# A change to a kernel

A Trainium2 kernel in raw Bass. Each change is traced through the code before it is run; then its result is given, and at the end why.

## The inputs

The reference program's inputs, by name, type and shape:

~~~text
x: float32 [4, 512, 128]
ctx_1024: float32 [4, 32, 128]
L0_xattn_wq: float32 [128, 128]
L0_xattn_bq: float32 [128]
L0_xattn_wk: float32 [128, 128]
L0_xattn_bk: float32 [128]
L0_xattn_wv: float32 [128, 128]
L0_xattn_bv: float32 [128]
L0_xattn_wo: float32 [128, 128]
L0_xattn_bo: float32 [128]
L0_ffn_Wr: float32 [128, 8]
L0_ffn_br: float32 [8]
L0_ffn_W_up: float32 [4, 128, 341]
L0_ffn_b_up: float32 [4, 341]
L0_ffn_W_down: float32 [8, 341, 128]
L0_ffn_b_down: float32 [8, 128]
L1_xattn_Wq: float32 [128, 128]
L1_xattn_Wkv: float32 [256, 128]
L1_xattn_Wout: float32 [128, 128]
L1_ffn_W1: float32 [8, 512, 128]
L1_ffn_b1: float32 [8, 512]
L1_ffn_W2: float32 [8, 128, 512]
L1_ffn_b2: float32 [8, 128]
~~~

## The kernel

This version passes the check below. Parts that the changes do not touch are left out, as marked.

~~~python
from contextlib import ExitStack
import numpy as np
import concourse.bass as bass
from concourse import mybir
B, SEQ, D = 4, 512, 128
KV = 32
P = 128
N_TOK = B * SEQ
TILES = N_TOK // P
TPB = SEQ // P
HEADS = (16, 8)
EXPERTS, GROUPS = 8, 4
CAP = N_TOK // EXPERTS
HALVES = CAP // P
F = int(D * 4 * (2.0 / 3.0))
FT = (F + P - 1) // P
BIAS_ROW = 96
F_LAST = BIAS_ROW
GEMMS, INTER = 8, 512
OT = INTER // P
TPG = TILES // GEMMS
BITS = 3
STEPS = 10
UPPER_STEPS = 4
FIRST_WIDE = 10
CANDS = (1 << BITS) - 1
ROW = D + EXPERTS
SLOT_B = 16
BELOW = (SLOT_B - 1) / 2
ROUND = 1.5 * 2.0 ** 27
EPS = 1e-5
WARM0 = 6, 4
KEEP_RAMP = 8
Y_BUFFERS = 3
SPARSE = EXPERTS - 2
DENSE_GROUP = SPARSE // 2
Y_OF = (0, 1, 2, 0, 1, 2)
DENSE_UPS = B * FT
WHILE_LN = 3
DENSE_EARLY = 7
PARTS = 2
PER = SPARSE // PARTS
PART_ROWS = SLOT_B * PER
LN_EXP = "natural_log_exp_and_others"
F32, F32R = mybir.dt.float32, mybir.dt.float32r
BF16, F16 = mybir.dt.bfloat16, mybir.dt.float16
I16, I32, U32 = mybir.dt.int16, mybir.dt.int32, mybir.dt.uint32
ALU = mybir.AluOpType
ACT = mybir.ActivationFunctionType
X_AXIS = mybir.AxisListType.X
def columns(**widths):
    at, out = 0, {}
    for name, width in widths.items():
        out[name] = (at, at + width)
        at += width
    return out, at
C32, C32_W = columns(ident=P, head0=16, head1=8, four0=4, four1=4, bv=P, ones=P, vmask0=P, vmask1=P, expert=PART_ROWS, crow=8)
CSUM, CSUM_W = columns(sum0=P, sum1=2 * 32, spread0=4 * P, spread1=4 * P)
CSM, CSM_W = columns(tri=P, ones=P, neg0=4 * P, neg1=2 * P)
C16, C16_W = columns(iota_a=PART_ROWS, iota_b=PART_ROWS, token=TILES * PART_ROWS, place=8 * P)
FIRST_W = C32["vmask0"][0]
W_Q, W_QS, W_K, W_KS, W_V, W_O = range(6)
class Chain:
    def __init__(self, engine, semaphore):
        self.engine, self.semaphore, self.count = engine, semaphore, 0
    def step(self, instruction):
        instruction.then_inc(self.semaphore, 1)
        self.count += 1
    def settle(self):
        self.engine.wait_ge(self.semaphore, self.count)
def build(nc, ins, out):
    with ExitStack() as ctx:
        def sb(name, shape, dt=F32):
            return ctx.enter_context(nc.sbuf_tensor(name, shape, dt))
        def sem(name):
            return ctx.enter_context(nc.semaphore(name))
        bank = [ctx.enter_context(nc.psum_tensor(f"bank{i}", [P, 512], F32)) for i in range(8)]
        TX = bank[0]
        ring = bank[1:4]
        score_bank = bank[4:6]
        ctx_bank, sum_bank = bank[6], bank[7]
        q1_bank = ctx_bank, sum_bank
        last_ctx, last_sum = ring[0], ring[1]
        w21_bank = TX, ring[2]
        fin_bank = ring[2], ctx_bank, score_bank[0], ring[0]
        dense_ring = bank[0], bank[1], bank[6], bank[7]
        dense_bank = (bank[3], bank[4], bank[0], bank[1]), (bank[7], bank[2], bank[0], bank[1])
        dispatch = nc.dram_tensor("dispatch_rows", [N_TOK, ROW], F32).ap()
        y = [nc.dram_tensor(f"y{i}", [N_TOK, D], F32).ap() for i in range(Y_BUFFERS)]
        c32 = sb("c32", [P, C32_W])
        csm = sb("csm", [P, CSM_W], F16)
        ident_bf = sb("ident_bf", [P, P], BF16)
        c16 = sb("c16", [P, C16_W], F16)
        kbits = sb("kbits", [P, STEPS * 8], I32)
        csum = sb("csum", [P, CSUM_W])
        def k32(name):
            return c32[:, C32[name][0]:C32[name][1]]
        def ksm(name):
            return csm[:, CSM[name][0]:CSM[name][1]]
        def ksum(name):
            return csum[:, CSUM[name][0]:CSUM[name][1]]
        def k16(name):
            return c16[:, C16[name][0]:C16[name][1]]
        w_att = [sb(f"w_att{a}", [P, 6, D]) for a in range(2)]
        b_col = sb("b_col", [P, 4])
# ... lines 106 to 109 left out
        wr = sb("wr", [P, 32])
        br = sb("br", [P, TILES * EXPERTS])
        w_up = sb("w_up", [P, GROUPS, FT, P])
        b_up = sb("b_up", [P, GROUPS, FT])
# ... lines 114 to 118 left out
        w21 = sb("w21", [P, GEMMS, D])
# ... lines 120 to 183 left out
        def mid(b, f):
            if f == FT - 1:
                return mid_last[b][:, :]
            home = (x_add, mid_one)[f]
            return home[:, TPB * b:TPB * (b + 1), :].rearrange("p j t -> p (j t)")
# ... lines 189 to 192 left out
        def y_last(b):
            if b == B - 1:
                return x_add[:, TPB * b:TPB * (b + 1), :]
            return w_up[:, :, :, :].rearrange("p g f d -> p (g f) d")[:, TPB * b:TPB * (b + 1), :]
# ... lines 197 to 199 left out
        load = {n: sem(f"load_{n}") for n in (
            "x0", "x1", "x2", "x3", "c32", "c32_first", "csm", "late", "kbits", "w_att0", "att1", "b_row",
            "rope0", "csum", "ctx", "router", "experts", "ffn1")}
# ... lines 203 to 247 left out
        att = [Attention(0), Attention(1)]
# ... lines 249 to 263 left out
        down_psum, expert_ready = sem("down_psum"), sem("expert_ready")
        added = [sem(f"added{i}") for i in range(Y_BUFFERS)]
        y_whole = sem("y_whole")
        y_half = [sem(f"y_half{i}") for i in range(2)]
        y_loaded = [sem(f"y_loaded{b}") for b in range(B)]
# ... lines 269 to 271 left out
        w21_psum, w21_ready = sem("w21_psum"), sem("w21_ready")
# ... lines 273 to 276 left out
        def counted_parts(s):
            cut = TILES // 2 if s < UPPER_STEPS else FIRST_WIDE
            return slice(0, cut), slice(cut, TILES)
        def tok(ap):
            return ap.rearrange("(p t) d -> p t d", t=TILES)
        def wait_tokens_early(engine, n, b, j=TPB - 1):
            on_dve = 1 + n // 2
            if b < on_dve:
                engine.wait_ge(xn_dve[n], TPB * b + j + 1)
            else:
                engine.wait_ge(xn_pool[n], b + 1 - on_dve)
        def wait_tokens_late(engine, n, b, j=TPB - 1):
            if b == B - 1:
                engine.wait_ge(xn_dve[n], j + 1)
            else:
                engine.wait_ge(xn_pool[n], b + 1)
        block = ctx.enter_context(nc.Block())
        @block.sync
        def _(sp):
            def get(dst, src, name):
                sp.dma_start(dst, src).then_inc(load[name], 16)
            def get_x(b):
                get(x_in[:, TPB * b:TPB * (b + 1), :], ins["x"][:, TPB * b:TPB * (b + 1), :], f"x{b}")
# ... lines 300 to 330 left out
            def wait_added(i):
                sp.wait_ge(added[i], 16 * HALVES * Y_OF.count(i))
            wait_added(0)
            sp.dma_start(y_back[0], tok(y[0])).then_inc(y_whole, 16)
            sp.wait_ge(expert_ready, HALVES * SPARSE)
            wait_added(1)
            for i in range(2):
                span = slice(TILES // 2 * i, TILES // 2 * (i + 1))
                sp.dma_start(y_back[1][:, span, :], tok(y[1])[:, span, :]).then_inc(y_half[i], 16)
            sp.wait_ge(dense_psum, 2 * B)
            sp.wait_ge(up_psum, SPARSE)
            wait_added(2)
            for b in range(B):
                span = slice(TPB * b, TPB * (b + 1))
                sp.dma_start(y_last(b), tok(y[2])[:, span, :]).then_inc(y_loaded[b], 16)
            for b in range(B):
                if b < 2:
# ... lines 348 to 352 left out
        def pe_transpose_context(pe, L):
            pe.wait_ge(load["ctx"], 16)
            pe.wait_ge(load["c32_first"], 16)
            nc.tensor.transpose(score_bank[0][:, 0:P], ctx_rows[:, :], k32("ident")).then_inc(L.ctx_psum, 1)
        def pe_project_keys(pe, L):
            W = w_att[L.a]
            pe.wait_ge(load["w_att0" if L.a == 0 else "att1"], 16 * (1 + L.a))
            pe.wait_ge(att[0].ctx_t_ready, 1)
            keys = ctx_t[:, :, 0, :]
            nc.tensor.matmul(L.k_bank[:, 0:P], W[:, W_K, :], keys, start=True, stop=True)
            nc.tensor.matmul(L.k_bank[:, P:2 * P], W[:, W_KS, :], keys, start=True, stop=True).then_inc(L.k_psum, 1)
        def pe_project_values(pe, L):
            for b in range(B):
                last = nc.tensor.matmul(L.v_bank[:, b * P:(b + 1) * P], ctx_t[:, b, :, :], w_att[L.a][:, W_V, :],
                                        start=True, stop=L.a == 1)
                if L.a == 0:
                    last = nc.tensor.matmul(L.v_bank[:, b * P:(b + 1) * P], k32("ones"), k32("bv"),
                                            start=False, stop=True)
            last.then_inc(L.v_psum, 1)
        def dve_rotate_keys(dve, chain, L):
# ... lines 373 to 375 left out
            ks = L.k_bank[:, P:2 * P].rearrange("p (b k) -> p b k", b=B)
            dve.wait_ge(load["rope0" if L.a == 0 else "att1"], 32)
            dve.wait_ge(L.k_psum, 1)
            if L.a == 0:
# ... lines 380 to 386 left out
        def dve_first_keys(dve, L):
            dve.wait_ge(load["c32_first"], 16)
            dve.wait_ge(L.k_rot_ready, 1)
            spread_keys(nc.vector, L, 0).then_inc(L.k_bd_dve, 1)
        def dve_values(dve, L):
            dve.wait_ge(load["c32"], 16)
            dve.wait_ge(L.v_psum, 1)
            vp = L.v_bank[:, :].rearrange("p (b e) -> p b e", b=B)
            mask = k32(f"vmask{L.a}")[:, None, :].to_broadcast([P, B, D])
            nc.vector.tensor_tensor(v_bd[:, :, :], vp, mask, ALU.mult).then_inc(L.v_bd_ready, 1)
        def four_heads(engine, L):
            o = k_bd[:, :, :].rearrange("p b (h k) -> p b h k", h=4)
            return engine.tensor_tensor(o, k_rot[:, :, None, :].to_broadcast([P, B, 4, KV]),
                                        k32(f"four{L.a}")[:, None, :, None].to_broadcast([P, B, 4, KV]), ALU.mult)
        def spread_keys(engine, L, b):
            o = k_bdr[:, b, 0:L.heads * KV].rearrange("p (h k) -> p h k", h=L.heads)
            return engine.tensor_tensor(o, k_rot[:, b:b + 1, :].to_broadcast([P, L.heads, KV]),
                                        k32(f"head{L.a}")[:, :, None].to_broadcast([P, L.heads, KV]), ALU.mult)
        def pe_transpose_tokens(pe, n, b, dst):
            for j in range(TPB):
                (wait_tokens_late if n % 2 else wait_tokens_early)(pe, n, b, j)
                last = nc.tensor.transpose(dst[:, j * P:(j + 1) * P], xn[:, TPB * b + j, :], k32("ident"))
            last.then_inc(xn_psum[n], 1)
        def use_max(L, b):
            return 2 if b == 0 else (2 + L.hg) * b
        def use_q(L, b):
            return 0 if b == 0 else (2 + L.hg) * (b - 1) + L.hg
        def ring_uses(L):
            return use_max(L, B - 1) + L.hg
        def pe_fill(pe, L, u):
            if u >= 3:
                pe.wait_ge(L.ring_read, u - 2)
            return ring[u % 3]
        def pe_project_q(pe, L, n, b):
            pe.wait_ge(xn_t_ready[n], b + 1)
            for i in range(2):
                q_product(L, b, i, pe_fill(pe, L, use_q(L, b) + i)).then_inc(L.ring_filled, 1)
        def q_product(L, b, i, dst):
            rhs = xn_t[:, TPB * b:TPB * (b + 1), :].rearrange("p j t -> p (j t)")
            return nc.tensor.matmul(dst[:, :], w_att[L.a][:, (W_Q, W_QS)[i], :], rhs, start=True, stop=True)
        def pe_project_q1(pe, L, n, i):
            pe.wait_ge(xn_t_ready[n], 2)
            if L.a == 1 and i == 0:
                pe.wait_ge(c21_copied, 2)
            q_product(L, 1, i, q1_bank[i]).then_inc(L.q1_psum, 1)
        def pe_max_scores(pe, L, b, i):
            width = L.heads * KV
            per = 512 // width
            dst = pe_fill(pe, L, use_max(L, b) + i)
            pe.wait_ge(L.qr_ready, b + 1)
            for k in range(per):
                j = i * per + k
                last = nc.tensor.matmul(dst[:, k * width:(k + 1) * width], q_tr[b % 2][:, j * P:(j + 1) * P],
                                        k_bdr[:, b, 0:width], start=True, stop=True)
            last.then_inc(L.ring_filled, 1)
        def pe_transpose_maxima(pe, L, n, b):
            rows_m = 2 * L.heads
            if b == B - 1:
                pe.wait_ge(xn_t_ready[n + 1], 1)
            pe.wait_ge(L.m_ready, b + 1)
            mt = TX[:, :].bitcast(BF16)
            for j in range(TPB):
                last = nc.tensor.transpose(mt[0:rows_m, j * P:(j + 1) * P], m_hl[b % 2][:, j, 0:rows_m], ident_bf[:, :])
            last.then_inc(L.m_psum, 1)
        def pe_scores(pe, L, b, g):
            v = L.hg * b + g
            if g == 0:
                pe.wait_ge(L.q_ready, b + 1)
                if L.a == 0 and b == 0:
                    pe.wait_ge(L.k_bd_pool, 1)
            if v >= 2:
                pe.wait_ge(L.probs_ready, v - 1)
            rows_g = slice(g * L.cols, (g + 1) * L.cols)
            nc.tensor.matmul(score_bank[v % 2][:, :], k_bd[rows_g, b, :], q_t[b % 2][rows_g, :],
                             start=True, stop=False)
        def pe_subtract_maxima(pe, L, b, g):
            if g == 0:
                pe.wait_ge(L.m_t_ready, b + 1)
            nc.tensor.matmul(score_bank[(L.hg * b + g) % 2][:, :], ksm(f"neg{L.a}")[:, g * P:(g + 1) * P], m_t[b % 2][:, :],
                             start=False, stop=True).then_inc(L.scores_ready, 1)
        def pe_spread(pe, L, b):
            dst = last_sum if b == B - 1 else sum_bank
            pe.wait_ge(L.recip_ready, b + 1)
            for c in range(4):
                last = nc.tensor.matmul(dst[:, c * P:(c + 1) * P], ksum(f"spread{L.a}")[:, c * P:(c + 1) * P],
                                        recip_few[:, :], start=True, stop=True)
            last.then_inc(L.spread_psum, 1)
        def act_spread(act, L, b):
            act.wait_ge(L.spread_psum, b + 1)
            if b >= 1:
                act.wait_ge(L.att_ready, b)
            nc.scalar.activation(recip[:, :], (last_sum if b == B - 1 else sum_bank)[:, :],
                                 ACT.Copy).then_inc(L.spread_ready, 1)
        def pe_values(pe, L, b):
            last_batch = b == B - 1
            if last_batch:
                pe.wait_ge(L.ring_read, ring_uses(L))
            for summing in (False, True):
# ... lines 485 to 492 left out
                if summing:
                    pe.wait_ge(load["csum"], 16)
                    for g in range(L.hg):
                        for c in range(4):
# ... lines 497 to 501 left out
                for g in range(L.hg):
                    pe.wait_ge(L.probs_ready, L.hg * b + g + 1)
                    last = nc.tensor.matmul(dst[g * L.cols:(g + 1) * L.cols, :], v_bd[:, b, g * L.cols:(g + 1) * L.cols],
                                            probs[(L.hg * b + g) % 4][:, :], start=True, stop=True)
                last.then_inc(L.ctx_ready, 1)
        def pe_project_out(pe, L, b):
            pe.wait_ge(L.att_ready, b + 1)
            if b == B - 1:
                pe.wait_ge(L.resid_done, b)
            for j in range(TPB):
                last = nc.tensor.matmul(sum_bank[:, j * P:(j + 1) * P], att_t[b % 2][:, j * P:(j + 1) * P],
                                        w_att[L.a][:, W_O, :], start=True, stop=True)
            last.then_inc(L.out_psum, 1)
        def keep_clock(n, dst):
            for _ in range(n):
                nc.tensor.matmul(dst[:, :], ksm("ones"), ksm("neg0"), start=True, stop=True)
        def pe_attention(pe, L, n, aside, ramp=None):
            def keys_ready(b):
                if L.a == 0 and b == 0:
                    pe.wait_ge(L.k_bd_dve, 1)
                else:
                    pe.wait_ge(L.k_bd_pool, b + 1 if L.a == 0 else b + 2)
            pe_transpose_tokens(pe, n, 0, TX)
            if L.a == 0:
                pe_project_keys(pe, L)
            pe_project_q(pe, L, n, 0)
            if L.a == 0:
                pe_project_values(pe, L)
            if L.a == 1:
                pe_transpose_tokens(pe, n, 1, sum_bank)
                ramp()
            keys_ready(0)
            for i in range(L.hg):
                pe_max_scores(pe, L, 0, i)
            for g in range(2):
                pe_scores(pe, L, 0, g)
            if L.a == 0:
                pe_transpose_tokens(pe, n, 1, sum_bank)
            pe.wait_ge(load["csm"], 16)
            pe.wait_ge(ident_ready, 1)
            pe.wait_ge(L.v_bd_ready, 1)
            for b in range(B):
                pe_transpose_maxima(pe, L, n, b)
                if b == 0:
                    pe_project_q1(pe, L, n, 0)
                    for g in range(2):
                        pe_subtract_maxima(pe, L, 0, g)
                    pe_project_q1(pe, L, n, 1)
                    for g in range(2, L.hg):
                        pe_scores(pe, L, 0, g)
                    for g in range(2, L.hg):
                        pe_subtract_maxima(pe, L, 0, g)
                    if L.a == 1:
                        keep_clock(KEEP_RAMP, TX)
                    pe_transpose_tokens(pe, n, 2, TX)
                    keys_ready(1)
                    for g in range(L.hg):
# ... lines 559 to 594 left out
        def act_tokens(act, n, b, src):
            act.wait_ge(xn_psum[n], b + 1)
            nc.scalar.activation(xn_t[:, TPB * b:TPB * (b + 1), :].rearrange("p j t -> p (j t)"), src[:, :],
                                 ACT.Copy).then_inc(xn_t_ready[n], 1)
        def act_attention(act, L, n, ramp=None):
            def tokens(b):
                act_tokens(act, n, b, sum_bank if b == 1 else TX)
            def rounded_q(b):
                act.wait_ge(L.q_ready, b + 1)
                nc.scalar.activation(q_tr[b % 2][:, :], q_t[b % 2][:, :], ACT.Copy).then_inc(L.qr_ready, 1)
            if L.a == 1:
                tokens(0)
                act_rough(act, n, 1)
            if L.a == 0:
                rounded_q(0)
                tokens(1)
            else:
                ramp(0)
                tokens(1)
                ramp(1)
                rounded_q(0)
                ramp(2)
                act_rough(act, n, 2)
            for b in range(B):
                rows_m = 2 * L.heads
                act.wait_ge(L.m_psum, b + 1)
                nc.scalar.activation(m_t[b % 2][0:rows_m, :], TX[:, :].bitcast(BF16)[0:rows_m, 0:SEQ],
                                     ACT.Copy).then_inc(L.m_t_ready, 1)
                if L.a == 0 and b == 0:
                    act_rough(act, n, 2)
                if 1 <= b < B - 1:
                    rounded_q(b + 1)
                for g in range(L.hg):
                    v = L.hg * b + g
                    act.wait_ge(L.scores_ready, v + 1)
                    if v >= 4:
                        act.wait_ge(L.sum_ready, (v - 4) // L.hg + 1)
                    nc.scalar.activation(probs[v % 4][:, :], score_bank[v % 2][:, :], ACT.Exp,
                                         scale=L.scale).then_inc(L.probs_ready, 1)
                    if v == 1:
                        rounded_q(1)
                    if g == 1 and b >= 1:
                        act_spread(act, L, b - 1)
                if b == 0:
                    act_rough(act, n, 3)
                if b + 2 < B:
                    tokens(b + 2)
                elif b == B - 2:
                    act_tokens(act, n + 1, 0, TX)
                if 1 <= b < B - 1:
                    act_rough(act, n + 1, b - 1)
            act_spread(act, L, B - 1)
            act_tokens(act, n + 1, 1, TX)
            act_rough(act, n + 1, B - 2)
# ... lines 649 to 682 left out
            def invert(b):
                dve.wait_ge(L.sum_ready, b + 1)
                nc.vector.reciprocal(recip_few[:, :], (last_sum if b == B - 1 else sum_bank)[:, 0:P]).then_inc(L.recip_ready, 1)
            def scale(b):
                dve.wait_ge(L.spread_ready, b + 1)
                nc.vector.tensor_tensor(att_t[b % 2][:, :], (last_ctx if b == B - 1 else ctx_bank)[:, :], recip[:, :],
                                        ALU.mult).then_inc(L.att_ready, 1)
            def residual(b):
                dve.wait_ge(L.out_psum, b + 1)
                if L.a == 0:
                    dve.wait_ge(bo_added, b + 1)
                span = slice(TPB * b, TPB * (b + 1))
                nc.vector.tensor_tensor(x_mid[:, span, :].rearrange("p j d -> p (j d)"), sum_bank[:, :],
                                        resid[:, span, :].rearrange("p j d -> p (j d)"),
                                        ALU.add).then_inc(L.resid_done, 1)
                dve.wait_ge(L.resid_done, b + 1)
                dve_moments(chain, n + 1, x_mid, b)
# ... lines 700 to 722 left out
        def dve_moments(chain, n, x, b):
            for t in range(TPB * b, TPB * (b + 1)):
                chain.step(nc.vector.bn_stats(stats[:, t, :], x[:, t, :]))
            chain.settle()
            for t in range(TPB * b, TPB * (b + 1)):
                last = nc.vector.bn_aggr(moments[:, t, :], stats[:, t, :])
            last.then_inc(moments_ready[n], 1)
        def rough_count(n, b):
            return B * n + b + 1
        def act_rough(act, n, b):
            span = slice(TPB * b, TPB * (b + 1))
            act.wait_ge(moments_ready[n], b + 1)
            nc.scalar.activation(ln_s[:, span], moments[:, span, 1], ACT.Ln, bias=eps[:, 0:1]).then_inc(log_ready, 1)
            act.wait_ge(log_ready, rough_count(n, b))
            nc.scalar.activation(rstd[:, span], ln_s[:, span], ACT.Exp, scale=-0.5).then_inc(rough_ready, 1)
        def dve_refine(dve, chain, n, b, batches=1):
            span = slice(TPB * b, TPB * (b + batches))
            r, a, v = rstd[:, span], ln_a[:, span], ln_v[:, span]
            dve.wait_ge(moments_ready[n], b + batches)
            chain.step(nc.vector.tensor_scalar(v, moments[:, span, 1], EPS, None, ALU.add))
            dve.wait_ge(rough_ready, rough_count(n, b + batches - 1))
            chain.step(nc.vector.scalar_tensor_tensor(a, r, -0.5, r, ALU.mult, ALU.mult))
            chain.settle()
            chain.step(nc.vector.tensor_tensor(a, a, v, ALU.mult))
            chain.settle()
            chain.step(nc.vector.scalar_tensor_tensor(r, a, 1.5, r, ALU.add, ALU.mult))
            chain.settle()
        def dve_normalise(x, n, t):
            nc.vector.tensor_scalar(xn[:, t, :], x[:, t, :], moments[:, t, 0:1], rstd[:, t:t + 1],
                                    ALU.subtract, ALU.mult).then_inc(xn_dve[n], 1)
# ... lines 753 to 767 left out
        def pool_centre(x, span):
            return nc.gpsimd.tensor_tensor(xn[:, span, :], x[:, span, :],
                                           moments[:, span, 0:1].to_broadcast([P, TPB, D]), ALU.subtract)
        def pool_normalise(pool, chain, x, n, b):
            pool_refine(pool, chain, n, b)
            if n == 1 or n == 3:
                pool.wait_ge(xn_psum[n - 1], b + 1)
            span = slice(TPB * b, TPB * (b + 1))
            chain.step(pool_centre(x, span))
            chain.settle()
            nc.gpsimd.tensor_tensor(xn[:, span, :], xn[:, span, :], rstd[:, span][:, :, None].to_broadcast([P, TPB, D]),
                                    ALU.mult).then_inc(xn_pool[n], 1)
        @block.gpsimd
        def _(pool):
            chain = Chain(pool, pool_step)
            P_ = nc.gpsimd
# ... lines 784 to 792 left out
            def keys(L):
                pool.wait_ge(L.k_rot_ready, 1)
                four_heads(P_, L).then_inc(L.k_bd_pool, 1)
                for b in range(B):
                    spread_keys(P_, L, b).then_inc(L.k_bd_pool, 1)
            pool.wait_ge(xn_dve[0], TPB)
            pool_normalise(pool, chain, x_in, 0, 1)
            pool.wait_ge(load["c32_first"], 16)
            pool.wait_ge(att[0].k_rot_ready, 1)
            four_heads(P_, att[0]).then_inc(att[0].k_bd_pool, 1)
            for b in range(1, B):
                if b > 1:
                    pool_normalise(pool, chain, x_in, 0, b)
                spread_keys(P_, att[0], b).then_inc(att[0].k_bd_pool, 1)
            pool.wait_ge(load["b_row"], 16)
            for b in range(B):
                P_.tensor_tensor(x_add[:, TPB * b:TPB * (b + 1), :], x_in[:, TPB * b:TPB * (b + 1), :],
                                 b_row[:, None, :].to_broadcast([P, TPB, D]), ALU.add).then_inc(bo_added, 1)
            for b in range(B - 1):
                pool_normalise(pool, chain, x_mid, 1, b)
            pool.wait_ge(att[0].scores_ready, B * att[0].hg)
            pool.wait_ge(xn_dve[1], TPB)
            keys(att[1])
            pool.wait_ge(att[0].out_psum, B)
            pool.wait_ge(att[1].k_bd_pool, 1 + B)
            for b in range(B):
                if b >= 1:
                    pool.wait_ge(mid_ones, b)
                P_.memset(mid(b, FT - 1)[BIAS_ROW:P, :], 1.0).then_inc(mid_ones, 1)
            def gather(e):
                if e == 0:
                    pool.wait_ge(dispatched[0], 16 * B)
                    pool.wait_ge(dispatched[1], 16)
                if e % PER == 0:
                    pool.wait_ge(ids_slots_ready, 2 * (e // PER) + 2)
                for h in range(HALVES):
                    c = h * EXPERTS + e
                    P_.indirect_dma_start(
                        rows[:, e * HALVES + h, :], None, dispatch,
                        bass.IndirectOffsetOnAxis(ap=slot_token[:, c:c + 1].bitcast(U32), axis=0)).then_inc(gathered[e], 16)
            def add(e):
                pool.wait_ge(expert_ready, HALVES * (e + 1))
                earlier = Y_OF[:e].count(Y_OF[e])
                first = earlier == 0
                if first:
                    pool.wait_ge(y_init, 16 * Y_BUFFERS)
                else:
                    pool.wait_ge(added[Y_OF[e]], 16 * HALVES * earlier)
                for h in range(HALVES):
                    c = h * EXPERTS + e
# ... lines 843 to 853 left out
            for b in range(2, B):
                span = slice(TPB * b, TPB * (b + 1))
                pool.wait_ge(y_loaded[b], 16)
                P_.tensor_tensor(x_in[:, span, :], x_in[:, span, :], y_last(b), ALU.add).then_inc(sum_pool, 1)
            for b in range(2, B):
                pool_normalise(pool, chain, x_in, 2, b)
            def add_bias(b):
                P_.tensor_tensor(x_add[:, TPB * b:TPB * (b + 1), :].rearrange("p (g t) d -> p g t d", t=TPG),
                                 x_mid[:, TPB * b:TPB * (b + 1), :].rearrange("p (g t) d -> p g t d", t=TPG),
                                 c21[:, 2 * b:2 * b + 2, :][:, :, None, :].to_broadcast([P, 2, TPG, D]),
                                 ALU.add).then_inc(x3c_ready, 1)
            def final(b):
                span = slice(TPB * b, TPB * (b + 1))
                pool.wait_ge(fin_copied, b + 1)
                pool.wait_ge(x3c_ready, b + 1)
                P_.tensor_tensor(xn[:, span, :], xn[:, span, :], x_add[:, span, :], ALU.add).then_inc(fin_pool, 1)
# ... lines 870 to 886 left out
        def _(act):
            def get(dst, src, name):
                act.dma_start(dst, src).then_inc(load[name], 16)
            probes = [0]
            def load_table(function):
                nc.scalar.activation(table_probe[:, probes[0]:probes[0] + 1], zero[:, 0:1], function)
                probes[0] += 1
            get(c32[:, 0:FIRST_W], ins["c32"][:, 0:FIRST_W], "c32_first")
            get(ctx_rows[:, :], ins["ctx"], "ctx")
            get(rope[0][:, :, :], ins["rope0"], "rope0")
            get(b_col[:, :], ins["b_col"], "rope0")
            act.wait_ge(zeroed, 1)
            nc.scalar.preload_act_table_set(LN_EXP)
            act_rough(act, 0, 0)
            act.wait_ge(att[0].ctx_psum, 1)
            nc.scalar.activation(
                ctx_t[:, :, :, :],
                score_bank[0][:, 0:P].rearrange("p (b k) -> p b k", b=B)[:, :, None, :].to_broadcast([P, B, 4, KV]),
                ACT.Copy).then_inc(att[0].ctx_t_ready, 1)
            act_tokens(act, 0, 0, TX)
            act_rough(act, 0, 1)
            nc.scalar.activation(ident_bf[:, :], k32("ident"), ACT.Copy).then_inc(ident_ready, 1)
            act_attention(act, att[0], 0)
            def combined(g):
                act.wait_ge(w21_psum, g + 1)
                nc.scalar.activation(w21[:, g, :], w21_bank[g % 2][:, 0:D], ACT.Copy).then_inc(w21_ready, 1)
            for g in range(WHILE_LN):
                combined(g)
            act_rough(act, 1, B - 1)
            act_tokens(act, 1, B - 2, ring[1])
            act_tokens(act, 1, B - 1, ring[0])
            act.wait_ge(logit_ready, 1)
            nc.scalar.activation(l_exp[:, :, :], logit[:, :, :], ACT.Exp).then_inc(l_exp_ready, 1)
            load_table(ACT.Silu)
            act.wait_ge(att[0].out_psum, B)
            for u in range(DENSE_UPS):
                b, f = u // FT, u % FT
                n = P if f < FT - 1 else F_LAST
                act.wait_ge(dense_up_psum, u + 1)
                nc.scalar.activation(mid(b, f)[0:n, :], dense_ring[u % 4][0:n, :], ACT.Silu,
                                     bias=b_up[0:n, DENSE_GROUP, f:f + 1]).then_inc(dense_mid, 1)
            def copy_rows(e):
                act.wait_ge(rows_psum, e + 1)
                if e >= 2:
                    act.wait_ge(up_psum, e - 1)
                nc.scalar.activation(rows_t[e % 2][:, :], bank[e % 2][:, 0:CAP], ACT.Copy).then_inc(rows_t_ready, 1)
            copy_rows(0)
            for e in range(SPARSE):
                if e + 1 < SPARSE:
                    copy_rows(e + 1)
                act.wait_ge(up_psum, e + 1)
                if e >= 2:
                    act.wait_ge(down_psum, e - 1)
                pair = bank[2 + 2 * (e % 2)], bank[3 + 2 * (e % 2)]
                for f in range(FT):
                    n = P if f < FT - 1 else F_LAST
# ... lines 943 to 946 left out
            for g in range(GEMMS):
                half = g // 4
                nc.scalar.activation(c_one[half][:, g % 4, :], bank[4][:, half * D:(half + 1) * D], ACT.Copy,
                                     scale=k32("crow")[:, g:g + 1]).then_inc(c_one_ready, 1)
            combined(WHILE_LN)
            act_rough(act, 2, 0)
            def ramp(step):
                if step == 0:
                    act.wait_ge(w21_psum, GEMMS)
                    nc.scalar.activation(w21[:, WHILE_LN + 1:GEMMS, :].rearrange("p g d -> p (g d)"), bank[5][:, :],
                                         ACT.Copy).then_inc(w21_ready, 1)
                else:
                    half = step - 1
                    act.wait_ge(cb_psum, half + 1)
                    nc.scalar.activation(c21[:, 4 * half:4 * half + 4, :].rearrange("p g d -> p (g d)"),
                                         (ring[2], ctx_bank)[half][:, :], ACT.Copy).then_inc(c21_copied, 1)
            act_attention(act, att[1], 2, ramp)
            for b in range(2):
                act.wait_ge(fin_psum, b + 1)
                nc.scalar.activation(xn[:, TPB * b:TPB * (b + 1), :].rearrange("p j d -> p (j d)"), fin_bank[b][:, :],
                                     ACT.Copy).then_inc(fin_copied, 1)
            for b, src in ((B - 2, TX), (B - 1, score_bank[1])):
                act_tokens(act, 3, b, src)
# ... lines 970 to 972 left out
        def _(dve):
            chain = Chain(dve, dve_step)
            V = nc.vector
            dve.wait_ge(load["x0"], 16)
            dve_moments(chain, 0, x_in, 0)
            dve_refine(dve, chain, 0, 0)
            for t in range(TPB):
                dve_normalise(x_in, 0, t)
            dve.wait_ge(load["x1"], 16)
            dve_moments(chain, 0, x_in, 1)
            dve_rotate_keys(dve, chain, att[0])
            def early0(step):
                if step == 0:
                    dve_first_keys(dve, att[0])
                elif step == 1:
                    dve_values(dve, att[0])
                else:
                    dve.wait_ge(load[f"x{step}"], 16)
                    dve_moments(chain, 0, x_in, step)
            dve_attention(dve, chain, att[0], 0, x_add, early0)
# ... lines 993 to 1008 left out
            dve.wait_ge(weight_ready, 1)
            dve.wait_ge(load["kbits"], 16)
            chain.step(V.tensor_copy(weight_hi[:, :, :], weight[:, :, :].bitcast(BF16)[:, :, 1:2 * EXPERTS:2]))
            between = {1: lambda: dve_values(dve, att[1])}
# ... lines 1013 to 1062 left out
            chain.settle()
            dve.wait_ge(load["late"], 32)
            digits = [k16(name).rearrange("p (a e) -> p a e", e=PER)[:, None, :, :].to_broadcast([P, TILES, SLOT_B, PER])
                      for name in ("iota_a", "iota_b")]
            token = k16("token").rearrange("p (t a e) -> p t a e", t=TILES, a=SLOT_B)
            def onehot(dst, i, part):
                return V.tensor_tensor(dst[part],
                                       pos_h[:, i, :, PER * part:PER * (part + 1)][:, :, None, :]
                                       .to_broadcast([P, TILES, SLOT_B, PER]), digits[i], ALU.is_equal)
            def numbers(part):
                V.tensor_tensor(onehot_b[part], onehot_b[part], token, ALU.mult).then_inc(onehot_ready, 1)
            def own(part):
                dve.wait_ge(ids_place_psum, 2 * part + 1)
                V.tensor_tensor(ids[:, part, :], bank[6 - part][0:PART_ROWS, 0:PART_ROWS], k32("expert")[0:PART_ROWS, :],
                                ALU.mult).then_inc(ids_slots_ready, 1)
            def slots(part):
                dve.wait_ge(ids_place_psum, 2 * part + 2)
                V.tensor_copy(slot_token[:, :].rearrange("p (h e) -> p h e", h=HALVES)[:, :, PER * part:PER * (part + 1)],
                              bank[7 - 5 * part][:, 0:HALVES * PER].rearrange("p (h e) -> p h e", h=HALVES)
                              ).then_inc(ids_slots_ready, 1)
# ... lines 1083 to 1096 left out
            def dense_sum(i, b, base):
                dve.wait_ge(dense_psum, B * i + b + 1)
                for j in range(TPB):
                    t = TPB * b + j
                    V.scalar_tensor_tensor(x_in[:, t, :], dense_bank[i][b][:, j * D:(j + 1) * D], dense_gate[:, t, i:i + 1],
                                           base[:, t, :], ALU.mult, ALU.add).then_inc(dense_added, 1)
            def scale_rows(e):
                dve.wait_ge(down_psum, e + 1)
                for h in range(HALVES):
                    V.tensor_scalar(expert_out[:, e, h, :], bank[6 + e % 2][:, h * D:(h + 1) * D],
                                    rows[:, e * HALVES + h, D + e:D + e + 1], None, ALU.mult).then_inc(expert_ready, 1)
            def add_back(i, ready, span):
                dve.wait_ge(ready, 16)
                chain.step(V.tensor_tensor(x_in[:, span, :], x_in[:, span, :], y_back[i][:, span, :], ALU.add))
# ... lines 1111 to 1127 left out
            def sum_up(b):
                span = slice(TPB * b, TPB * (b + 1))
                dve.wait_ge(y_loaded[b], 16)
                V.tensor_tensor(x_in[:, span, :], x_in[:, span, :], y_last(b), ALU.add).then_inc(x2_ready, 1)
                dve.wait_ge(x2_ready, b + 1)
                dve_moments(chain, 2, x_in, b)
# ... lines 1134 to 1141 left out
            def early2(step):
                if step in (1, 3):
                    b = 2 + step // 2
                    dve.wait_ge(sum_pool, b - 1)
                    dve_moments(chain, 2, x_in, b)
# ... lines 1147 to 1154 left out
                dve.wait_ge(fin_psum, b + 1)
                for j in range(TPB):
                    t = TPB * b + j
                    if b == B - 1 and j == TPB // 2:
                        dve.wait_ge(fin_psum, B + 1)
                    src = last_sum if b == B - 1 and j >= TPB // 2 else fin_bank[b]
                    V.scalar_tensor_tensor(xn[:, t, :], src[:, j * D:(j + 1) * D], rstd[:, t:t + 1],
                                           x_add[:, t, :], ALU.mult, ALU.add).then_inc(fin_ready, 1)
        @block.tensor
        def _(pe):
            def raise_clock(n):
                for _ in range(n):
                    nc.tensor.matmul(TX[:, 0:P], zero[:, :], zero[:, :], start=True, stop=True)
            pe.wait_ge(zeroed, 1)
            raise_clock(WARM0[0])
            pe_transpose_context(pe, att[0])
            raise_clock(WARM0[1])
            def combined(g):
                if g == 0:
                    pe.wait_ge(load["ffn1"], 48)
                    pe.wait_ge(xn_t_ready[1], 2)
                if 2 <= g <= WHILE_LN:
                    pe.wait_ge(w21_ready, g - 1)
                if g <= WHILE_LN:
                    dst = w21_bank[g % 2][:, 0:D]
                else:
                    dst = bank[5][:, (g - WHILE_LN - 1) * D:(g - WHILE_LN) * D]
                for k in range(OT):
                    last = nc.tensor.matmul(dst, w1[:, g, k, :], w2t[:, g, k, :], start=(k == 0), stop=(k == OT - 1))
                last.then_inc(w21_psum, 1)
            pe_attention(pe, att[0], 0, lambda: combined(0))
            for g in range(1, WHILE_LN):
                combined(g)
            def dense_up(u):
                b, f = u // FT, u % FT
                if u == 0:
                    pe.wait_ge(load["experts"], 48)
                if u >= 4:
                    pe.wait_ge(dense_mid, u - 3)
                nc.tensor.matmul(dense_ring[u % 4][:, :], w_up[:, DENSE_GROUP, f, :],
                                 xn_t[:, TPB * b:TPB * (b + 1), :].rearrange("p j t -> p (j t)"),
                                 start=True, stop=True).then_inc(dense_up_psum, 1)
            def dense_down(i, t):
                b, j = t // TPB, t % TPB
                pe.wait_ge(dense_mid, FT * (b + 1))
                if i == 0 and t == 0:
                    pe.wait_ge(mid_ones, B)
                    pe.wait_ge(att[1].v_bd_ready, 1)
                for f in range(FT):
                    last = nc.tensor.matmul(dense_bank[i][b][:, j * D:(j + 1) * D], mid(b, f)[:, j * P:(j + 1) * P],
                                            w_down[:, SPARSE + i, f, :], start=(f == 0), stop=(f == FT - 1))
                if j == TPB - 1:
                    last.then_inc(dense_psum, 1)
            def dense_down_batch(i, b):
                for t in range(TPB * b, TPB * (b + 1)):
                    dense_down(i, t)
            def route(b):
                pe.wait_ge(xn_t_ready[1], b + 1)
                for t in range(TPB * b, TPB * (b + 1)):
                    last = nc.tensor.matmul(bank[5][:, t * EXPERTS:(t + 1) * EXPERTS], xn_t[:, t, :], wr[:, 0:EXPERTS],
                                            start=False, stop=True, skip_group_check=True)
                return last
            pe.wait_ge(load["router"], 32)
            nc.tensor.matmul(bank[5][:, 0:TILES * EXPERTS], k32("ones"), br[:, :], start=True, stop=True,
                             skip_group_check=True)
            route(0)
            pe_transpose_tokens(pe, 1, B - 2, ring[1])
            route(1)
            pe_transpose_tokens(pe, 1, B - 1, ring[0])
            for b in range(B - 2, B):
                last = route(b)
            last.then_inc(router_psum, 1)
            pe_project_values(pe, att[1])
            dense_up(0)
            def bias_rows(half):
                for k in range(OT):
                    for q in range(4):
                        g = 4 * half + q
                        last = nc.tensor.matmul(bank[4][32 * q:32 * q + 32, half * D:(half + 1) * D], b1c[:, k, :],
                                                w2t[:, g, k, :], start=(k == 0), stop=(k == OT - 1),
                                                skip_group_check=True)
                last.then_inc(c_psum, 1)
            def bias_everywhere(half):
                pe.wait_ge(c_one_ready, 4 * (half + 1))
                nc.tensor.matmul((ring[2], ctx_bank)[half][:, :], k32("ones"),
                                 c_one[half].rearrange("p g d -> p (g d)"),
                                 start=True, stop=True).then_inc(cb_psum, 1)
            for s in range(STEPS):
                for t in range(TILES):
                    for i, part in enumerate(counted_parts(s)):
                        if t == part.start:
                            pe.wait_ge(above_ready, 2 * s + 1 + i)
                    last = nc.tensor.matmul(bank[2][:, 0:CANDS * EXPERTS], ksm("ones"), above[:, :, t, :],
                                            start=(t == 0), stop=(t == TILES - 1))
                last.then_inc(counted, 1)
                dense_up(s + 1)
                if STEPS - TPB <= s:
                    dense_down(0, s - (STEPS - TPB))
            pe.wait_ge(picks_ready, 2)
            pre = bank[5][:, 0:2 * (TILES + 1) * EXPERTS].rearrange("p (k t e) -> p k t e", k=2, t=TILES + 1)
            nc.tensor.matmul(pre, ksm("tri"), picks[:, :, :, :], start=True, stop=True)
            for t in range(TILES):
                last = nc.tensor.matmul(pre[:, :, t + 1:TILES + 1, :], ksm("ones"),
# ... lines 1258 to 1263 left out
            def slots_of(part):
                pe.wait_ge(onehot_ready, 2 * part + 2)
                if part == 0:
                    pe.wait_ge(dense_mid, DENSE_UPS)
                for t in range(TILES):
                    last = nc.tensor.matmul(bank[6 - part][0:PART_ROWS, 0:PART_ROWS], onehot_b[part][:, t, :, :],
                                            onehot_a[part][:, t, :, :], start=(t == 0), stop=(t == TILES - 1))
                last.then_inc(ids_place_psum, 1)
            def place(part):
                pe.wait_ge(ids_slots_ready, 2 * part + 1)
                by_a = ids[:, part, :].rearrange("p (h l e) -> p l h e", h=HALVES, l=8)
                dst = bank[7 - 5 * part][:, 0:HALVES * PER].rearrange("p (h e) -> p h e", h=HALVES)
                for l in range(8):
                    last = nc.tensor.matmul(dst, k16("place")[0:PART_ROWS, l * P:(l + 1) * P], by_a[:, l, :, :],
                                            start=(l == 0), stop=(l == 7))
                last.then_inc(ids_place_psum, 1)
# ... lines 1280 to 1288 left out
            def transpose_rows(e):
                pe.wait_ge(gathered[e], 16 * HALVES)
                if e < 2:
                    pe.wait_ge(dense_added, TPB * (3 + e))
                for h in range(HALVES):
                    last = nc.tensor.transpose(bank[e % 2][:, h * P:(h + 1) * P], rows[:, e * HALVES + h, 0:D],
                                               k32("ident"))
                last.then_inc(rows_psum, 1)
            def up(e):
                pe.wait_ge(rows_t_ready, e + 1)
                if e >= 2:
                    pe.wait_ge(hidden_ready, FT * (e - 1))
                else:
                    pe.wait_ge(dense_added, TPB * (1 + e))
                pair = bank[2 + 2 * (e % 2)], bank[3 + 2 * (e % 2)]
                for f in range(FT):
                    last = nc.tensor.matmul(pair[f // 2][:, (f % 2) * CAP:(f % 2 + 1) * CAP], w_up[:, e // 2, f, :],
                                            rows_t[e % 2][:, :], start=True, stop=True)
                last.then_inc(up_psum, 1)
            def down(e):
                if e >= 2:
                    pe.wait_ge(expert_ready, HALVES * (e - 1))
                pe.wait_ge(hidden_ready, FT * (e + 1))
                for h in range(HALVES):
                    for f in range(FT):
                        last = nc.tensor.matmul(bank[6 + e % 2][:, h * D:(h + 1) * D], hidden[e % 2][:, f, h * P:(h + 1) * P],
                                                w_down[:, e, f, :], start=(f == 0), stop=(f == FT - 1))
                last.then_inc(down_psum, 1)
            transpose_rows(0)
            up(0)
            transpose_rows(1)
            for e in range(SPARSE):
                if e + 1 < SPARSE:
                    up(e + 1)
                if e + 2 < SPARSE:
                    transpose_rows(e + 2)
                if e == 1:
                    pe.wait_ge(dense_added, TILES + TPB)
                if e == SPARSE - 1:
                    dense_down_batch(1, 1)
                down(e)
            for b in range(2, B):
                dense_down_batch(1, b)
            for half in range(2):
                bias_rows(half)
            for g in range(WHILE_LN, GEMMS):
                combined(g)
            def ramp():
                pe.wait_ge(w21_ready, WHILE_LN + 1)
                for half in range(2):
                    bias_everywhere(half)
                pe.wait_ge(w21_ready, WHILE_LN + 2)
                pe.wait_ge(c21_copied, 1)
            def combined_ffn(b):
                pe.wait_ge(xn_t_ready[3], b + 1)
                if b == 1:
                    pe.wait_ge(att[1].att_ready, B - 1)
                for j in range(TPB):
                    t = TPB * b + j
                    dst = last_sum if b == B - 1 and j >= TPB // 2 else fin_bank[b]
                    last = nc.tensor.matmul(dst[:, j * D:(j + 1) * D], xn_t[:, t, :], w21[:, t // TPG, :],
                                            start=True, stop=True)
                    if j == TPB - 1 or (b == B - 1 and j == TPB // 2 - 1):
                        last.then_inc(fin_psum, 1)
            pe_attention(pe, att[1], 2, lambda: combined_ffn(0), ramp)
            combined_ffn(1)
            pe_transpose_tokens(pe, 3, B - 2, TX)
            combined_ffn(B - 2)
            pe_transpose_tokens(pe, 3, B - 1, score_bank[1])
            combined_ffn(B - 1)
def _rope_table(heads, interleaved):
# ... lines 1360 to 1371 left out
def _swap(heads, interleaved):
    hd = D // heads
    c = np.arange(D)
    return c ^ 1 if interleaved else np.where(c % hd < hd // 2, c + hd // 2, c - hd // 2)
# ... lines 1376 to 1380 left out
    def put(dst, table, name, value):
        dst[:, table[name][0]:table[name][1]] = value
# ... lines 1383 to 1398 left out
    csm = np.zeros((P, CSM_W), np.float16)
# ... lines 1400 to 1417 left out
def kernel(**inputs):
# ... lines 1419 to 1421 left out
    c32, csum, csm, c16, kbits = _constants()
    c32[0, C32["bv"][0]:C32["bv"][1]] = g["L0_xattn_bv"]
    sw = [_swap(HEADS[0], True), _swap(HEADS[1], False)]
    def stack(ws):
        return np.ascontiguousarray(np.stack(ws, axis=1))
# ... lines 1427 to 1434 left out
    arrays = {
# ... lines 1436 to 1443 left out
        "br": np.pad(np.tile(g["L0_ffn_br"], TILES).reshape(1, TILES * EXPERTS), ((0, P - 1), (0, 0))),
# ... lines 1445 to 1455 left out
    for name, a in arrays.items():
        a = np.ascontiguousarray(a)
        feed[f"in_{name}"] = a
        ins[name] = nc.dram_tensor(f"in_{name}", a.shape, mybir.dt.from_np(a.dtype), kind="ExternalInput").ap()
    out = nc.dram_tensor("out", (P, TILES, D), F32, kind="ExternalOutput").ap()
# ... lines 1461 to 1464 left out
~~~

## The check

Each version is built for the chip and then run in the instruction-level simulator with its race detector on. The run must end, and the outputs must be finite and agree with the reference within bounds. A version can fail by a data race, a semaphore race, a deadlock, NaN or inf, wrong values, a read of memory that it has not written, or a refusal by the build. The simulator fills memory that was never written with NaN and refuses most reads of bytes that still belong to an earlier tile.

## Change 1, to the kernel above

~~~diff
--- before.py
+++ after.py
@@ -31,6 +31,9 @@
 EPS = 1e-5
 WARM0 = 6, 4
 KEEP_RAMP = 8
+KEEP_VALUES = 7
+KEEP_ROUTER = 2
+KEEP_BACK = 8, 8, 12
 Y_BUFFERS = 3
 SPARSE = EXPERTS - 2
 DENSE_GROUP = SPARSE // 2
@@ -81,7 +84,7 @@
         ctx_bank, sum_bank = bank[6], bank[7]
         q1_bank = ctx_bank, sum_bank
         last_ctx, last_sum = ring[0], ring[1]
-        w21_bank = TX, ring[2]
+        w21_bank = TX, ring[2], score_bank[0], ring[2]
         fin_bank = ring[2], ctx_bank, score_bank[0], ring[0]
         dense_ring = bank[0], bank[1], bank[6], bank[7]
         dense_bank = (bank[3], bank[4], bank[0], bank[1]), (bank[7], bank[2], bank[0], bank[1])
@@ -527,6 +530,8 @@
             pe_project_q(pe, L, n, 0)
             if L.a == 0:
                 pe_project_values(pe, L)
+                pe.wait_ge(load["csm"], 16)
+                keep_clock(KEEP_VALUES, ctx_bank)
             if L.a == 1:
                 pe_transpose_tokens(pe, n, 1, sum_bank)
                 ramp()
@@ -909,15 +914,16 @@
             act_attention(act, att[0], 0)
             def combined(g):
                 act.wait_ge(w21_psum, g + 1)
-                nc.scalar.activation(w21[:, g, :], w21_bank[g % 2][:, 0:D], ACT.Copy).then_inc(w21_ready, 1)
-            for g in range(WHILE_LN):
-                combined(g)
+                nc.scalar.activation(w21[:, g, :], w21_bank[g][:, 0:D], ACT.Copy).then_inc(w21_ready, 1)
+            combined(0)
             act_rough(act, 1, B - 1)
             act_tokens(act, 1, B - 2, ring[1])
+            combined(1)
             act_tokens(act, 1, B - 1, ring[0])
             act.wait_ge(logit_ready, 1)
             nc.scalar.activation(l_exp[:, :, :], logit[:, :, :], ACT.Exp).then_inc(l_exp_ready, 1)
             load_table(ACT.Silu)
+            combined(2)
             act.wait_ge(att[0].out_psum, B)
             for u in range(DENSE_UPS):
                 b, f = u // FT, u % FT
@@ -1173,18 +1179,13 @@
                 if g == 0:
                     pe.wait_ge(load["ffn1"], 48)
                     pe.wait_ge(xn_t_ready[1], 2)
-                if 2 <= g <= WHILE_LN:
-                    pe.wait_ge(w21_ready, g - 1)
                 if g <= WHILE_LN:
-                    dst = w21_bank[g % 2][:, 0:D]
+                    dst = w21_bank[g][:, 0:D]
                 else:
                     dst = bank[5][:, (g - WHILE_LN - 1) * D:(g - WHILE_LN) * D]
                 for k in range(OT):
                     last = nc.tensor.matmul(dst, w1[:, g, k, :], w2t[:, g, k, :], start=(k == 0), stop=(k == OT - 1))
                 last.then_inc(w21_psum, 1)
-            pe_attention(pe, att[0], 0, lambda: combined(0))
-            for g in range(1, WHILE_LN):
-                combined(g)
             def dense_up(u):
                 b, f = u // FT, u % FT
                 if u == 0:
@@ -1214,18 +1215,24 @@
                     last = nc.tensor.matmul(bank[5][:, t * EXPERTS:(t + 1) * EXPERTS], xn_t[:, t, :], wr[:, 0:EXPERTS],
                                             start=False, stop=True, skip_group_check=True)
                 return last
-            pe.wait_ge(load["router"], 32)
-            nc.tensor.matmul(bank[5][:, 0:TILES * EXPERTS], k32("ones"), br[:, :], start=True, stop=True,
-                             skip_group_check=True)
-            route(0)
+            def route_first():
+                pe.wait_ge(load["router"], 32)
+                nc.tensor.matmul(bank[5][:, 0:TILES * EXPERTS], k32("ones"), br[:, :], start=True, stop=True,
+                                 skip_group_check=True)
+                route(0)
+            pe_attention(pe, att[0], 0, route_first)
+            route(1)
+            combined(0)
             pe_transpose_tokens(pe, 1, B - 2, ring[1])
-            route(1)
+            combined(1)
+            keep_clock(KEEP_ROUTER, bank[4])
             pe_transpose_tokens(pe, 1, B - 1, ring[0])
             for b in range(B - 2, B):
                 last = route(b)
             last.then_inc(router_psum, 1)
             pe_project_values(pe, att[1])
             dense_up(0)
+            combined(2)
             def bias_rows(half):
                 for k in range(OT):
                     for q in range(4):
@@ -1333,6 +1340,12 @@
                 bias_rows(half)
             for g in range(WHILE_LN, GEMMS):
                 combined(g)
+            pe.wait_ge(expert_ready, HALVES * SPARSE)
+            keep_clock(KEEP_BACK[0], ctx_bank)
+            pe.wait_ge(y_half[0], 16)
+            keep_clock(KEEP_BACK[1], ctx_bank)
+            pe.wait_ge(y_loaded[0], 16)
+            keep_clock(KEEP_BACK[2], ctx_bank)
             def ramp():
                 pe.wait_ge(w21_ready, WHILE_LN + 1)
                 for half in range(2):
~~~

### Trace

1. Hunks, in order.
 - Constants: `KEEP_VALUES = 7`, `KEEP_ROUTER = 2`, `KEEP_BACK = 8, 8, 12`.
 - `w21_bank` becomes bank0, bank3, bank4, bank3, indexed by g rather than g % 2.
 - `pe_attention`, layer 0: a wait on `csm` and 7 filler matmuls into `ctx_bank` (bank6) after `pe_project_values`.
 - ACT: the copies `combined(0..2)` are spread between `act_rough(act, 1, 3)`, `act_tokens(1, 2)`, `act_tokens(1, 3)` and the Silu table load.
 - PE `combined`: the wait `w21_ready >= g - 1` is removed and the index changed.
 - PE: the layer 0 `aside` becomes `route_first` (bank5). `route(1)`, `combined(0)`, `combined(1)`, 2 fillers into bank4 and `combined(2)` after `dense_up(0)` are placed anew.
 - PE after `combined(3..7)`: 28 fillers into bank6 behind `expert_ready`, `y_half[0]` and `y_loaded[0]`.

2. Filler operands. `keep_clock` multiplies `ksm("ones")` (128 by 128, fp16) by `ksm("neg0")` (128 by 512, fp16) into 512 fp32 columns, one full bank. That is legal. The data comes from the `csm` load, and the new wait of 16 precedes the first use. The later `csm` wait remains and is already met.

3. Does the filler in bank6 destroy layer 0 values or keys not yet read by DVE? `L.v_bank` and `L.k_bank` are set in `__init__`, which is left out. Before `pe.wait_ge(L.v_bd_ready, 1)` PE writes ring[0..2] (uses 0 to 5), banks 4 and 5 for scores 0 and 1, and bank7 for `pe_transpose_tokens(pe, n, 1, sum_bank)`. So the printed writes leave two natural homes for the values: TX and bank6. TX is free then, since `pe_project_q` has waited `xn_t_ready[0] >= 1`, and its next write, `pe_transpose_maxima`, follows the `v_bd_ready` wait. Keys can sit in bank5 or bank7, whose next writes follow `q_ready`. A layout with bank6 free is consistent with every printed wait. No printed line shows a conflict, but none excludes one. This stays as a risk. The next printed bank6 write is `q_product` into `q1_bank[0]`, also on PE, and MATMULs complete in program order.

4. `route_first` in the `aside`. The position is left out. The old `aside` was `combined(0)`, which waited `xn_t_ready[1] >= 2`. ACT gives count 2 only in `act_tokens(act, n + 1, 1, TX)`, after `act_spread(act, L, B - 1)`, which needs `spread_psum` 4 from `pe_spread(3)`. The passing code did not deadlock, so `pe_spread(3)` and `pe_values(3)` precede the `aside`.
 - Bank5 last held an odd-numbered score, v = 15 (hg = 512/128 = 4). `pe_values(3)` waits `probs_ready` 16, so that Exp has finished reading before the bias matmul starts.
 - `route(0)` waits `xn_t_ready[1] >= 1`, already reachable.
 - `load["router"]` is a DMA load; its issue lines are left out.

5. Bank5 accumulation. The bias matmul with start=True over 128 columns clears the bank's bits and sets those columns. `route(0)` to `route(3)` then add with start=False. Printed PE writes between them are `sum_bank`, bank0, ring[1], bank3, bank4 and ring[0]; none touches bank5. By the Trainium skill's page on PSUM the clear is per bank, so `combined` with start=True in other banks leaves these bits alone. Closed, apart from lines of `pe_attention` left out.

6. Did later PE writes rely on the old wait for count 2 inside the `aside`? `pe_project_out(3)` waits `att_ready` 4, which follows ACT's read of last_sum and DVE's read of last_ctx. `route(1)` then waits `xn_t_ready[1] >= 2` before `combined(0)` writes TX, so ACT's TX read is over. ring[1], written next by the transpose, was last read by `act_spread(3)` and `invert(3)`, both before count 2.

7. Copies and reuse of banks.
 - g = 0: ACT reads bank0 before `act_tokens(1, 2)`, which makes count 3. `route(2)` waits 3, ahead of `dense_up(0)` into bank0.
 - g = 1: ACT reads bank3 before `act_tokens(1, 3)`, count 4. `route(3)` waits 4, ahead of `pe_project_values(pe, att[1])` and of any dense write of bank3.
 - g = 2: ACT reads bank4 before the first dense Silu. `dense_down` waits `dense_mid >= 3` at least, so the read is over before any dense write there.
 - g = 3: bank3 again, much later. `down(4)` waited `hidden_ready` 15, so expert 4's hidden values have been taken. The removed wait, w21_ready 2, was met long before. The first ramp step still waits `w21_ready` 4.

8. Is bank4 holding layer 1 values when `combined(2)` writes it? The v bank is again in the omitted `__init__`. In the search, before `dense_down`, PE uses bank2 and `dense_ring` 0, 1, 6, 7, and bank5 holds the router's logits when the values are projected, so layer 1 values are in bank3 or bank4. `dense_down` waits `att[1].v_bd_ready` at t = 0, exactly when bank3 is first written (t = 0..3). That fits bank3. The wait would also cover bank4, so this is an inference. The bank4 filler comes before that projection, and the last Exp of bank4, v = 14, is covered by `probs_ready` 16.

9. Deadlock on the new ACT order.
 - ACT `combined(0)` waits `w21_psum` 1; PE reaches it after count 2, which ACT has already given.
 - `act_rough(1, 3)` then feeds DVE's normalisation of batch 3.
 - PE's transpose of batch 2 needs Pool and `act_rough(1, 2)`, the last act of `act_attention`.
 - ACT `combined(1)` waits `w21_psum` 2; PE issues it right after that transpose, without needing batch 3.
 - ACT `combined(2)` waits `w21_psum` 3; PE has `router_psum`, `pe_project_values` and `dense_up(0)` before it, none waiting on Silu. `dense_up(4)` is the first to wait `dense_mid`, after ACT passes `combined(2)`.
 The order is acyclic. Counts remain in order, 1 to 8.

10. Fillers before layer 1. Bank6 is last read by `scale_rows(4)`; `expert_ready >= 12` covers both of its halves. `y_half[0]` and `y_loaded[0]` each receive one increment of 16, so no other increment can meet those waits. SP's `y_loaded` DMA waits `dense_psum` 8, `up_psum` 6 and `wait_added(2)`; PE has issued all its part, and the adds depend on Pool and DVE. No cycle. `bias_everywhere(1)` writes bank6 afterwards on PE with start=True.

11. Weighing. The riskiest new accesses are the 7 fillers in bank6 beside the layer 0 values, and `combined(2)` in bank4 beside the layer 1 values. Both depend on omitted bank choices, and the printed waits fit TX and bank3, which leave them safe. The bank5 move is closed by `pe.wait_ge(L.probs_ready, L.hg * b + g + 1)` at 16. A failure would most likely be a PE write against a DVE read. The forecast is a pass.

Verdict before the run: it passes the check (chance of passing: 73 in 100).

### Result

The version passed the check. It also gave the right result on a Trainium2 chip.

## Why change 1 passed

A near version failed with a data race:

~~~text
PsumBankConflict: PSUM bank conflict (core 0): PE WRITE(bank6) and the earlier DVE READ(bank6) both use PSUM bank 6, partitions 0-31, and nothing orders them: the earlier instruction is DVE instruction #243 and engine PE is only synchronized with DVE instructions through #241.
[cut]
~~~

From that version to this one:

~~~diff
--- before.py
+++ after.py
@@ -1341,4 +1341,5 @@
             for g in range(WHILE_LN, GEMMS):
                 combined(g)
+            pe.wait_ge(expert_ready, HALVES * SPARSE)
             keep_clock(KEEP_BACK[0], ctx_bank)
             pe.wait_ge(y_half[0], 16)
~~~

The easiest place to break is the first of the three filler runs before layer 1: `keep_clock(KEEP_BACK[0], ctx_bank)` makes PE overwrite all of bank6 eight times. Bank6 is also the even experts' output bank. `scale_rows(e)` on DVE reads `bank[6 + e % 2]`, so the last reader of bank6 is `scale_rows(4)`, in two halves.

PE's own earlier waits do not reach that reader. `down(5)` waits `expert_ready` for HALVES * (5 - 1) = 8, which covers experts 0 to 3 only. Its `hidden_ready` wait orders the hidden values, not the scaled outputs.

The new line `pe.wait_ge(expert_ready, HALVES * SPARSE)` waits for 12. The halves of expert 4 are increments 9 and 10, so both reads have ended.

The near version differs only by lacking this line. Its message names a PE write and an earlier DVE read of bank6, with PE synchronised through DVE #241 but not #243. That read is likely a half of `scale_rows(4)`; the message does not name the source line. The second filler run would have been covered, since SP issues the `y_half` loads after its own `expert_ready` wait.

The rule is the message's: two engines using one PSUM bank and quadrant must be ordered. The Trainium skill's page on PSUM states the same.

The trace in hindsight. The forecast was right. Step 10 decided it: it names `scale_rows(4)` as the last reader of bank6 and closes it with `expert_ready` at 12, where 10 would already cover both halves. Its count of 28 fillers (8 + 8 + 12) holds.

Step 11 ranked two other places as riskiest: the layer 0 fillers in bank6 and `combined(2)` in bank4. Steps 3 and 8 rested on left-out bank choices in `__init__`, and step 4 inferred the place of the `aside` in `pe_attention`. The pass settles that the race detector finds no conflict at any of them, but does not reveal which banks hold the values. The near version shows that the bank6 fillers before layer 1 were the place that really depended on one line.

To carry over. When filler matmuls are added into a PSUM bank, find the last reader of that bank on another engine and check that a PE wait before the first filler covers that reader; here the last `down` wait stopped at 8 and the reader's halves were 9 and 10.
